# A change to a kernel

A Trainium2 kernel in Tile for eight cores. Each change is traced through the code before it is run; then its result is given, and at the end why.

## The inputs

From the reference program:

~~~python
kernel_name = 'mk_decoder_preln_d1_seqx_r8_3f6fa4'
~~~

The reference program's inputs, by name, type and shape, before any split over the cores:

~~~text
x: bfloat16 [16, 256, 128]
ctx_1024: bfloat16 [16, 64, 128]
L0_attn_Wq: bfloat16 [128, 128]
L0_attn_Wk: bfloat16 [128, 128]
L0_attn_Wv: bfloat16 [128, 128]
L0_attn_Wo: bfloat16 [128, 128]
L0_attn_gamma: bfloat16 [128]
L0_attn_beta: bfloat16 [128]
L0_xattn_Wk: bfloat16 [128, 128]
L0_xattn_Wv: bfloat16 [128, 128]
L0_xattn_bv: bfloat16 [128]
L0_xattn_Wq: bfloat16 [128, 128]
L0_xattn_bq: bfloat16 [128]
L0_xattn_Wo: bfloat16 [128, 128]
L0_xattn_bo: bfloat16 [128]
L0_ffn_Wr: bfloat16 [128, 8]
L0_ffn_br: bfloat16 [8]
L0_ffn_W1: bfloat16 [8, 128, 512]
L0_ffn_b1: bfloat16 [8, 512]
L0_ffn_W2: bfloat16 [8, 512, 128]
L0_ffn_b2: bfloat16 [8, 128]
~~~

## The kernel

This version passes the check below.

~~~python
import math
from concourse import mybir
from concourse.masks import make_identity
BF = mybir.dt.bfloat16
F32 = mybir.dt.float32
ALU = mybir.AluOpType
ACT = mybir.ActivationFunctionType
AX = mybir.AxisListType
_C8 = ("core_a", "core_b", "hbm")
def input_shard_spec():
    return {"x": (_C8, None, None), "ctx_1024": (_C8, None, None)}
def kernel(tc, ins, outs):
    nc = tc.nc
    out = outs[0]
    from contextlib import ExitStack
    with ExitStack() as es:
        const = es.enter_context(tc.sbuf_pool(name="const", bufs=1))
        work = es.enter_context(tc.sbuf_pool(name="work", bufs=2))
        hp = es.enter_context(tc.sbuf_pool(name="hp", bufs=6))
        psb = es.enter_context(tc.psum_pool(name="psb", bufs=2))
        psa = es.enter_context(tc.psum_pool(name="psa", bufs=2))
        psm = es.enter_context(tc.psum_pool(name="psm", bufs=1))
        turn = [0]
        def mmb(b):
            def alloc(shape, dt=F32):
                return psm.tile(shape, dt, name="mm%d" % b, tag="mm%d" % b, bufs=1)
            return alloc
        def mm(shape, dt=F32):
            turn[0] ^= 1
            return mmb(turn[0])(shape, dt)
        def acc(shape, dt=F32):
            return psa.tile(shape, dt, name="acc", tag="acc")
        def vcopy(o, i):
            nc.vector.tensor_copy(o, i)
        def acopy(o, i):
            nc.scalar.copy(o, i)
        ident = const.tile([128, 128], BF, name="ident")
        make_identity(nc, ident[:])
        ones = const.tile([1, 128], BF, name="ones")
        nc.vector.memset(ones[:], 1.0)
        eps = const.tile([128, 1], F32, name="eps")
        nc.vector.memset(eps[:], 1e-5)
        vxs = [const.tile([128, 2, 16, 9], BF, name="vx%d" % b) for b in range(2)]
        xn3 = const.tile([128, 4, 128], BF, name="xn3")
        for b in range(2):
            nc.vector.memset(vxs[b][:, :, :, 8:9], 1.0)
        nc.vector.memset(xn3[:, :, 0:1], 1.0)
        vo = const.tile([128, 129], BF, name="vo")
        nc.vector.memset(vo[:, 128:129], 1.0)
        with tc.block(schedule_with_timeline_sim=True):
            x_sb = const.tile([128, 4, 128], BF, name="x_sb")
            nc.sync.dma_start(
                out=x_sb[:].rearrange("q (b i) d -> q b (i d)", i=2), in_=ins["x"].rearrange("b (q i) d -> q b (i d)", i=2)
            )
            wraw = {}
            def load_w(k, eng):
                wt = const.tile([128, 128], BF, name="raw_" + k)
                eng.dma_start(out=wt[:], in_=ins["L0_" + k][:, :])
                wraw[k] = wt
            load_w("attn_Wk", nc.scalar)
            load_w("attn_Wq", nc.sync)
            load_w("attn_Wv", nc.scalar)
            load_w("xattn_Wv", nc.scalar)
            nc.scalar.preload_act_table_set("natural_log_exp_and_others")
            ctx_sb = const.tile([128, 128], BF, name="ctx_sb")
            nc.sync.dma_start(out=ctx_sb[:], in_=ins["ctx_1024"].rearrange("b s d -> (b s) d"))
            load_w("xattn_Wk", nc.sync)
            load_w("xattn_Wq", nc.sync)
            load_w("attn_Wo", nc.sync)
            load_w("xattn_Wo", nc.sync)
            def colvec(k):
                t = const.tile([128, 1], BF, name="c_" + k)
                nc.gpsimd.dma_start(out=t[:], in_=ins["L0_" + k].rearrange("(p o) -> p o", o=1))
                return t
            gam = colvec("attn_gamma")
            bet = colvec("attn_beta")
            bq = colvec("xattn_bq")
            bv = colvec("xattn_bv")
            bo = const.tile([1, 128], BF, name="bo")
            nc.gpsimd.dma_start(out=bo[:], in_=ins["L0_xattn_bo"].rearrange("(o p) -> o p", o=1))
            w1 = const.tile([128, 8, 512], BF, name="w1")
            w1r = const.tile([128, 8, 512], BF, name="w1r")
            w2 = const.tile([128, 8, 4, 128], BF, name="w2")
            wr = const.tile([128, 8], BF, name="wr")
            wrr = const.tile([128, 8], BF, name="wrr")
            b2 = const.tile([8, 128], BF, name="b2")
            nc.sync.dma_start(out=wr[:], in_=ins["L0_ffn_Wr"][:, :])
            nc.sync.dma_start(out=wrr[:], in_=ins["L0_ffn_Wr"][0:1, :].to_broadcast([128, 8]))
            nc.sync.dma_start(out=b2[:], in_=ins["L0_ffn_b2"][:, :])
            for h in range(2):
                s = slice(4 * h, 4 * h + 4)
                nc.sync.dma_start(out=w1[:, s, :], in_=ins["L0_ffn_W1"][s].rearrange("e d f -> d e f"))
                nc.sync.dma_start(
                    out=w1r[:, s, :], in_=ins["L0_ffn_W1"][s, 0:1].rearrange("e d f -> d e f").to_broadcast([128, 4, 512])
                )
                nc.sync.dma_start(out=w2[:, s, :, :], in_=ins["L0_ffn_W2"][s].rearrange("e (p k) d -> p e k d", k=4))
            hm = const.tile([128, 4], F32, name="hm")
            nc.vector.tensor_reduce(hm[:], ident[:].rearrange("p (g j w) -> p j g w", g=4, j=4), axis=AX.XY, op=ALU.add)
            pts = [const.tile([128, 2, 512], BF, name="pt%d" % n) for n in range(10)]
            for pt in pts:
                nc.gpsimd.memset(pt[:, :, 0:128], 0.0)
            kdiv = const.tile([128, 8], F32, name="kdiv")
            for k in range(8):
                nc.gpsimd.memset(kdiv[:, k : k + 1], 1.0 / (k + 1))
            mhalf = const.tile([128, 2], F32, name="mhalf")
            nc.gpsimd.memset(mhalf[:], -0.5)
            smask = const.tile([128, 32], F32, name="smask")
            nc.gpsimd.memset(smask[:], 1.0)
            nc.gpsimd.memset(smask[:, 0::8], 0.0)
            cmat = const.tile([128, 128], BF, name="cmat")
            nc.vector.tensor_scalar(cmat[:], ident[:], -1.0 / 128.0, None, op0=ALU.add)
            gamf = const.tile([128, 1], F32, name="gamf")
            nc.gpsimd.tensor_copy(gamf[:], gam[:])
            def big2w(shape, dt):
                return psb.tile(shape, dt, name="big", tag="big")
            def transposed(src, pool=mm):
                p = pool([128, 128], BF)
                nc.tensor.transpose(p[:], src, ident[:])
                return p
            def wT(k, perm=False, ev=vcopy, pool=mm):
                p = transposed(wraw[k][:], pool)
                t = const.tile([128, 128], BF, name="T_" + k)
                if perm:
                    ev(t[:].rearrange("p (h d) -> p h d", h=16), p[:].rearrange("p (d h) -> p h d", h=16))
                else:
                    ev(t[:], p[:])
                return t
            def stats(src, name, pool=False):
                st = work.tile([128, 2, 6], F32, name="st_" + name)
                mv = work.tile([128, 2, 2], F32, name="mv_" + name)
                rs = work.tile([128, 2], F32, name="rs_" + name)
                for i in range(2):
                    nc.vector.bn_stats(st[:, i, :], src(i))
                    nc.vector.bn_aggr(mv[:, i, :], st[:, i, :])
                if not pool:
                    nc.scalar.activation(rs[:], mv[:, :, 1], ACT.Ln, bias=eps[:])
                    nc.scalar.activation(rs[:], rs[:], ACT.Exp, scale=-0.5)
                else:
                    ve = work.tile([128, 2], F32, name="ve_" + name)
                    nc.vector.tensor_scalar(ve[:], mv[:, :, 1], 1e-5, None, op0=ALU.add)
                    nc.gpsimd.tensor_tensor(rs[:], ve[:], mhalf[:], op=ALU.pow)
                return mv, rs
            def apply_ln(dst, src, mv, rs, i):
                nc.vector.tensor_scalar(dst, src, mv[:, i, 0:1], rs[:, i : i + 1], op0=ALU.subtract, op1=ALU.mult)
            def to_T(srcs, name, mm, ev=vcopy):
                dst = work.tile([128, 256], BF, name="T_" + name)
                p = mm([128, 256], BF)
                for i in range(2):
                    nc.tensor.transpose(p[:, i * 128 : (i + 1) * 128], srcs(i), ident[:])
                ev(dst[:], p[:])
                return dst
            W = {}
            kTs, qms, vlast = {}, {}, {}
            def ln1(b):
                xn1 = work.tile([128, 2, 128], BF, name="xn1")
                mv, rs = stats(lambda i: x_sb[:, 2 * b + i, :], "x1")
                for i in range(2):
                    apply_ln(xn1[:, i, :], x_sb[:, 2 * b + i, :], mv, rs, i)
                dst = work.tile([128, 256], BF, name="T_x1")
                p = mm([128, 2, 128], BF)
                for i in range(2):
                    nc.tensor.transpose(p[:, i, :], xn1[:, i, :], ident[:])
                vcopy(dst[:].rearrange("d (q i) -> d i q", i=2), p[:])
                return dst
            def qkv_proj(b, xT):
                kT = work.tile([128, 256], BF, name="kT")
                qm = work.tile([128, 4, 256], BF, name="qm")
                pk = mm([128, 256])
                nc.tensor.matmul(pk[:], lhsT=W["kT"][:], rhs=xT[:], start=True, stop=True)
                pq = mm([128, 256])
                nc.tensor.matmul(pq[:], lhsT=W["qT"][:], rhs=xT[:], start=True, stop=True)
                vcopy(kT[:], pk[:])
                if b == 0:
                    nc.scalar.activation(qm[:, 0, :], pq[:], ACT.Copy, scale=hm[:, 0:1])
                for j in range(1 if b == 0 else 0, 4):
                    nc.vector.tensor_scalar(qm[:, j, :], pq[:], hm[:, j : j + 1], None, op0=ALU.mult)
                pv = acc([128, 2, 128])
                for t in range(2):
                    nc.tensor.matmul(pv[:, t, :], lhsT=xT[:, t * 128 : (t + 1) * 128], rhs=W["vT"][:], start=True, stop=True)
                vlast[b] = nc.vector.tensor_copy(vxs[b][:, :, :, 0:8], pv[:].rearrange("p t (h d) -> p t h d", d=8))
                kTs[b], qms[b] = kT, qm
            def attn(b, hooks=()):
                kT, qm, vx = kTs[b], qms[b], vxs[b]
                pv = acc([128, 2, 16, 9])
                hooks = list(hooks)
                scs = {}
                def scores(n):
                    jj, gg = n // 2, (n % 2) * 2
                    sc = psb.tile([128, 2, 512], F32, name="big", tag="big")
                    for u in range(2):
                        r = slice(32 * (gg + u), 32 * (gg + u) + 32)
                        nc.tensor.matmul(sc[:, u, 0:128], lhsT=kT[r, 128:256], rhs=qm[r, jj, 128:256], start=True, stop=True)
                        nc.tensor.matmul(sc[:, u, 128:384], lhsT=kT[r, 0:128], rhs=qm[r, jj, 0:256], start=True, stop=True)
                    scs[n] = sc
                scores(0)
                scores(1)
                for n in range(8):
                    jj, gg = n // 2, (n % 2) * 2
                    sc = scs.pop(n)
                    pt = pts[(8 * b + n) % len(pts)]
                    nc.scalar.activation(pt[:, :, 128:512], sc[:, :, 0:384], ACT.Exp, scale=1.0 / math.sqrt(8.0))
                    dg = pt[:, :, 128:384].rearrange("p u (c t) -> p u c t", c=2)
                    nc.gpsimd.affine_select(
                        out=dg, in_=dg, pattern=[[0, 2], [0, 2], [1, 128]], compare_op=ALU.is_ge,
                        fill=0.0, base=0, channel_multiplier=-1,
                    )
                    if n + 2 < 8:
                        scores(n + 2)
                    if hooks:
                        hooks.pop(0)()
                    for u in range(2):
                        h = 4 * (gg + u) + jj
                        for i in range(2):
                            nc.tensor.matmul(pv[:, i, h, :], lhsT=pt[:, u, 256 + i : 512 : 2], rhs=vx[:, 0, h, :], start=True, stop=False)
                            nc.tensor.matmul(pv[:, i, h, :], lhsT=pt[:, u, i:256:2], rhs=vx[:, 1, h, :], start=False, stop=True)
                assert not hooks
                rsum = work.tile([128, 2, 16, 1], F32, name="rsum")
                qkv = work.tile([128, 2, 128], BF, name="qkv")
                nc.vector.reciprocal(rsum[:], pv[:, :, :, 8:9])
                norm = nc.vector.tensor_tensor(
                    qkv[:].rearrange("p i (h d) -> p i h d", d=8), pv[:, :, :, 0:8], rsum[:].to_broadcast([128, 2, 16, 8]), op=ALU.mult
                )
                return qkv, norm
            sc2 = 1.0 / math.sqrt(128.0)
            def chain(b, qkv):
                mm = mmb(b)
                qT = to_T(lambda i: qkv[:, i, :], "q", mm)
                mv, rs = stats(lambda i: qkv[:, i, :], "q", pool=(b == 1))
                x2 = work.tile([128, 2, 128], F32, name="x2")
                p = mm([128, 2, 128])
                for i in range(2):
                    nc.tensor.matmul(p[:, i, :], lhsT=qT[:, i * 128 : (i + 1) * 128], rhs=W["wc"][:], start=True, stop=True)
                for i in range(2):
                    nc.vector.scalar_tensor_tensor(
                        x2[:, i, :], p[:, i, :], rs[:, i : i + 1], W["xb"][:, 2 * b + i, :], op0=ALU.mult, op1=ALU.add
                    )
                mv, rs = stats(lambda i: x2[:, i, :], "x2", pool=(b == 1))
                xn2 = work.tile([128, 2, 128], BF, name="xn2")
                for i in range(2):
                    apply_ln(xn2[:, i, :], x2[:, i, :], mv, rs, i)
                xn2T = to_T(lambda i: xn2[:, i, :], "x2", mm)
                r = slice(b * 64, b * 64 + 64)
                p = mm([128, 256])
                nc.tensor.matmul(p[r, :], lhsT=W["A"][:, r], rhs=xn2T[:], start=True, stop=True)
                px = work.tile([128, 256], BF, name="px")
                nc.scalar.activation(px[r, :], p[r, :], ACT.Exp, scale=sc2, bias=W["cb"][r, :])
                x3 = work.tile([128, 2, 128], F32, name="x3")
                pv = mm([128, 2, 129])
                for i in range(2):
                    nc.tensor.matmul(pv[:, i, :], lhsT=px[r, i * 128 : (i + 1) * 128], rhs=vo[r, :], start=True, stop=True)
                rx = work.tile([128, 2, 1], F32, name="rx")
                nc.vector.reciprocal(rx[:], pv[:, :, 128:129])
                for i in range(2):
                    nc.vector.scalar_tensor_tensor(x3[:, i, :], pv[:, i, 0:128], rx[:, i, :], x2[:, i, :], op0=ALU.mult, op1=ALU.add)
                mv, rs = stats(lambda i: x3[:, i, :], "x3", pool=(b == 1))
                for i in range(2):
                    nc.vector.tensor_scalar(
                        xn3[:, 2 * b + i, 1:128], x3[:, i, 1:128], mv[:, i, 0:1], rs[:, i : i + 1], op0=ALU.subtract, op1=ALU.mult
                    )
                xn3T = to_T(lambda i: xn3[:, 2 * b + i, :], "x3", mm)
                return x3, xn3T
            def gates(b, xn3T):
                mm = mmb(b)
                pr = mm([128, 2, 8])
                for i in range(2):
                    nc.tensor.matmul(pr[:, i, :], lhsT=xn3T[:, i * 128 : (i + 1) * 128], rhs=wr[:], start=True, stop=True)
                sh = [128, 2, 8]
                v = nc.vector
                zs = work.tile(sh, F32, name="zs")
                for i in range(2):
                    v.max(zs[:, i, :], pr[:, i, :])
                cz = work.tile([128, 2, 2, 8], F32, name="cz")
                cs = work.tile([128, 2, 2, 8], F32, name="cs")
                zo = work.tile(sh, F32, name="zo")
                top = zs[:, :, 0:1].to_broadcast(sh)
                v.tensor_tensor(cz[:, 0], zs[:], top, op=ALU.subtract)
                v.tensor_tensor(cz[:, 1], cz[:, 0], cz[:, 0], op=ALU.mult)
                v.tensor_tensor(zo[:], pr[:], top, op=ALU.subtract)
                v.tensor_tensor_scan(
                    cs[:].rearrange("p q i k -> p (q i k)"), smask[:], cz[:].rearrange("p q i k -> p (q i k)"), 0.0, op0=ALU.mult, op1=ALU.add
                )
                kd = kdiv[:].rearrange("p (o k) -> p o k", o=1).to_broadcast(sh)
                mean = work.tile(sh, F32, name="mean")
                dk = work.tile(sh, F32, name="dk")
                dl = work.tile(sh, F32, name="dl")
                v.tensor_tensor(mean[:], cs[:, 0], kd, op=ALU.mult)
                v.scalar_tensor_tensor(dk[:], cs[:, 1], -4.0, kd, op0=ALU.add, op1=ALU.mult)
                v.tensor_tensor(dl[:], mean[:], mean[:], op=ALU.mult)
                v.tensor_tensor(dl[:], dl[:], dk[:], op=ALU.subtract)
                v.tensor_scalar(dl[:], dl[:], 1e-18, None, op0=ALU.max)
                nc.scalar.activation(dl[:], dl[:], ACT.Ln)
                nc.scalar.activation(dl[:], dl[:], ACT.Exp, scale=0.5)
                tau = work.tile(sh, F32, name="tau")
                sup = work.tile(sh, F32, name="sup")
                ts = work.tile([128, 2, 1], F32, name="ts")
                v.tensor_tensor(tau[:], mean[:], dl[:], op=ALU.subtract)
                v.tensor_tensor(sup[:], tau[:], cz[:, 0], op=ALU.is_le)
                v.scalar_tensor_tensor(sup[:], tau[:], 4.0, sup[:], op0=ALU.add, op1=ALU.mult)
                v.tensor_reduce(ts[:, :, 0], sup[:], axis=AX.X, op=ALU.max)
                v.scalar_tensor_tensor(zo[:], zo[:], 4.0, ts[:].to_broadcast(sh), op0=ALU.add, op1=ALU.subtract)
                v.scalar_tensor_tensor(zo[:], zo[:], 0.0, zo[:], op0=ALU.max, op1=ALU.mult)
                v.tensor_reduce(ts[:, :, 0], zo[:], axis=AX.X, op=ALU.add)
                v.reciprocal(ts[:], ts[:])
                g = work.tile(sh, F32, name="g")
                gb = work.tile(sh, BF, name="gb")
                v.tensor_tensor(zo[:], zo[:], ts[:].to_broadcast(sh), op=ALU.mult)
                v.scalar_tensor_tensor(g[:], zo[:], 1e-9, zo[:], op0=ALU.is_gt, op1=ALU.mult)
                nc.gpsimd.tensor_copy(gb[:], g[:])
                pg = mm([8, 256], BF)
                for i in range(2):
                    nc.tensor.transpose(pg[:, i * 128 : (i + 1) * 128], gb[:, i, :], ident[:])
                gT = work.tile([8, 256], BF, name="gT")
                vcopy(gT[:], pg[:])
                return g, gT
            def ffn(b, x3, xn3T, g, gT, on_dve):
                ygs = []
                y = None
                part = work.tile([128, 2, 128], F32, name="part")
                ob = work.tile([128, 256], BF, name="ob")
                for e in range(8):
                    ph = psb.tile([128, 4, 256], F32, name="big", tag="big")
                    for k in range(4):
                        nc.tensor.matmul(ph[:, k, :], lhsT=w1[:, e, k::4], rhs=xn3T[:], start=True, stop=True)
                    ht = hp.tile([128, 4, 256], BF, name="ht", tag="ht", bufs=12)
                    if e in on_dve:
                        nc.vector.tensor_scalar(ht[:], ph[:], 0.0, None, op0=ALU.max)
                    else:
                        nc.scalar.activation(ht[:], ph[:], ACT.Relu)
                    if e == 6:
                        p = acc([128, 2, 128])
                        for n in range(6):
                            nc.tensor.matmul(
                                p[:].rearrange("p i d -> p (i d)"), lhsT=ident[:], rhs=ygs[n // 2][:, n % 2].rearrange("p i d -> p (i d)"),
                                start=(n == 0), stop=(n == 5),
                            )
                            if n == 0:
                                for i in range(2):
                                    nc.tensor.matmul(p[:, i, :], lhsT=gT[:, i * 128 : (i + 1) * 128], rhs=b2[:], start=False, stop=False)
                        nc.vector.tensor_tensor(part[:], p[:], x3[:], op=ALU.add)
                    if e % 2 == 0 or e >= 6:
                        y = acc([128, 2, 2, 128] if e < 6 else [128, 1, 2, 128])
                    yy = y[:, e % 2] if e < 6 else y[:, 0]
                    for i in range(2):
                        for k in range(4):
                            nc.tensor.matmul(
                                yy[:, i, :], lhsT=ht[:, k, i * 128 : (i + 1) * 128], rhs=w2[:, e, k, :], start=(k == 0), stop=(k == 3)
                            )
                    if e >= 6:
                        for i in range(2):
                            dst = part[:, i, :] if e == 6 else ob[:, i * 128 : (i + 1) * 128]
                            nc.vector.scalar_tensor_tensor(
                                dst, yy[:, i, :], g[:, i, e : e + 1], part[:, i, :], op0=ALU.mult, op1=ALU.add
                            )
                    elif e % 2 == 1:
                        yg = hp.tile([128, 2, 2, 128], BF, name="yg", tag="yg", bufs=6)
                        gv = g[:, :, e - 1 : e + 1].rearrange("p i e -> p e i").unsqueeze(3).to_broadcast([128, 2, 2, 128])
                        nc.vector.tensor_tensor(yg[:], y[:], gv, op=ALU.mult)
                        ygs.append(yg)
                    yield ob
            W["kT"] = wT("attn_Wk", ev=acopy)
            W["qT"] = wT("attn_Wq", ev=acopy)
            xT0 = ln1(0)
            W["vT"] = wT("attn_Wv", perm=True)
            qkv_proj(0, xT0)
            xT1 = ln1(1)
            def big2():
                return psb.tile([128, 4, 128], BF, name="big", tag="big")
            wk2T = const.tile([128, 4, 128], BF, name="wk2T")
            p = big2()
            for n, src in enumerate([ctx_sb, wraw["xattn_Wk"], wraw["xattn_Wv"], wraw["xattn_Wo"]]):
                nc.tensor.transpose(p[:, n, :], src[:], ident[:])
            acopy(wk2T[:], p[:])
            ctxT, k2T, v2T, o2T = (wk2T[:, n, :] for n in range(4))
            woT_f = const.tile([128, 128], BF, name="woT_f")
            woT = const.tile([128, 128], BF, name="woT")
            p = transposed(wraw["attn_Wo"][:], big2w)
            acopy(woT_f[:], p[:])
            nc.scalar.activation(woT[:], p[:], ACT.Copy, scale=gamf[:])
            p = acc([128, 2, 128])
            nc.tensor.matmul(p[:, 0, :], lhsT=k2T, rhs=ctxT, start=True, stop=True)
            nc.tensor.matmul(p[:, 1, :], lhsT=v2T, rhs=ctxT, start=True, stop=True)
            kpT = const.tile([128, 128], BF, name="kpT")
            vT2 = const.tile([128, 128], BF, name="vT2")
            acopy(kpT[:], p[:, 0, :])
            nc.vector.tensor_scalar(vT2[:], p[:, 1, :], bv[:], None, op0=ALU.add)
            betb = const.tile([128, 128], BF, name="betb")
            nc.gpsimd.tensor_copy(betb[:], bet[:].to_broadcast([128, 128]))
            def prep_A():
                p = mm([128, 129])
                nc.tensor.matmul(p[:, 0:128], lhsT=wraw["xattn_Wq"][:], rhs=kpT[:], start=True, stop=True)
                nc.tensor.matmul(p[:, 128:129], lhsT=kpT[:], rhs=bq[:], start=True, stop=True)
                W["A"] = const.tile([128, 128], BF, name="A")
                vcopy(W["A"][:], p[:, 0:128])
                W["cb"] = const.tile([128, 1], F32, name="cb")
                nc.vector.tensor_scalar(W["cb"][:], p[:, 128:129], sc2, None, op0=ALU.mult)
            def prep_o():
                p = mm([128, 2, 128])
                nc.tensor.matmul(p[:, 0, :], lhsT=cmat[:], rhs=woT[:], start=True, stop=True)
                nc.tensor.matmul(p[:, 1, :], lhsT=betb[:], rhs=woT_f[:], start=True, stop=True)
                W["wc"] = const.tile([128, 128], BF, name="wc")
                vcopy(W["wc"][:], p[:, 0, :])
                W["xb"] = const.tile([128, 4, 128], F32, name="xb")
                nc.vector.tensor_tensor(W["xb"][:], p[:, 1, :].unsqueeze(1).to_broadcast([128, 4, 128]), x_sb[:], op=ALU.add)
            def prep_vo():
                p = mm([128, 128])
                nc.tensor.matmul(p[:], lhsT=vT2[:], rhs=o2T, start=True, stop=False)
                nc.tensor.matmul(p[:], lhsT=ones[:], rhs=bo[:], start=False, stop=True)
                vcopy(vo[:, 0:128], p[:])
            def fold_wr():
                with tc.issue_after(vlast[1].ins):
                    nc.vector.tensor_tensor(wr[:], wr[:], wrr[:], op=ALU.subtract)
                nc.sync.dma_start(out=wr[0:1], in_=ins["L0_ffn_br"].rearrange("(o p) -> o p", o=1))
            qkv0, norm0 = attn(0, [lambda: None, lambda: qkv_proj(1, xT1), prep_o, prep_A, prep_vo, fold_wr])
            def fold_w1(es):
              with tc.issue_after(norm0.ins):
                for e in es:
                    nc.vector.tensor_tensor(w1[:, e, :], w1[:, e, :], w1r[:, e, :], op=ALU.subtract)
                if es[-1] % 4 == 3:
                    s = slice(es[-1] - 3, es[-1] + 1)
                    nc.sync.dma_start(out=w1[0:1, s], in_=ins["L0_ffn_b1"][s].rearrange("(o e) f -> o e f", o=1))
            x3_0, xn3T_0 = chain(0, qkv0)
            gates0 = gates(0, xn3T_0)
            qkv1, _ = attn(1, [lambda: fold_w1((0, 1)), lambda: fold_w1((2, 3)), lambda: fold_w1((4, 5)), lambda: fold_w1((6, 7))])
            x3_1, xn3T_1 = chain(1, qkv1)
            gates1 = gates(1, xn3T_1)
            for ob0 in ffn(0, x3_0, xn3T_0, *gates0, ()):
                pass
            steps1 = ffn(1, x3_1, xn3T_1, *gates1, (6,))
            for _ in range(3):
                next(steps1)
        every = const.tile([128, 8, 2, 256], BF, name="every")
        with tc.collective(replica_groups=[list(range(8))], shared_outs=[every[:]], sems=2) as cc:
            def send(b, ob):
                cc.remote_dma_broadcast_einops(every[:, :, b, :], ob[:], remote_sem=cc.sems[b], repeat="R p f -> S p R f")
            def store(b):
                cc.wait_inc(cc.sems[b], 16, acquire=[every[:]])
                nc.sync.dma_start(out=out.rearrange("(r b) (q i) d -> b q r (i d)", r=8, i=2)[b], in_=every[:, :, b, :])
            send(0, ob0)
            with tc.block(schedule_with_timeline_sim=True):
                for ob1 in steps1:
                    pass
            store(0)
            send(1, ob1)
            store(1)
~~~

## The check

Each version is built for the chip and then run in the instruction-level simulator with its race detector on. The run must end, and the outputs must be finite and agree with the reference within bounds. A version can fail by a data race, a semaphore race, a deadlock, NaN or inf, wrong values, a read of memory that it has not written, or a refusal by the build. The simulator fills memory that was never written with NaN and refuses most reads of bytes that still belong to an earlier tile. Tile gives a tile its slot at its first write; tiles of one tag take their slots in the order in which the code first writes them, while other ready work may be reordered; a deadlock over slots is found when the kernel is built. The race detector takes semaphore waits and drains, with what follows from them, as order. Queue order serves between TensorE's matmuls and transposes, except in the row-tile case below; on another engine it does not order a compute instruction's write after an earlier compute instruction's read, whatever the distance. It also counts as data races, when nothing orders them, two engines on one PSUM bank and 32-partition quadrant, reads included; two matmuls from different row tiles of one tiling mode into one bank and quadrant; and two Pool instructions in which different Q7 cores both read or both write the same 16 partitions, the cores being counted from each operand's start partition. A wait on an engine's compute instruction covers its earlier compute instructions. Most reads of SBUF or PSUM bytes last written under another tensor's name are refused, padding included.

## Change 1, to the kernel above

~~~diff
--- before.py
+++ after.py
@@ -49,9 +49,8 @@
         nc.vector.memset(vo[:, 128:129], 1.0)
         with tc.block(schedule_with_timeline_sim=True):
             x_sb = const.tile([128, 4, 128], BF, name="x_sb")
-            nc.sync.dma_start(
-                out=x_sb[:].rearrange("q (b i) d -> q b (i d)", i=2), in_=ins["x"].rearrange("b (q i) d -> q b (i d)", i=2)
-            )
+            for g in range(2):
+                nc.sync.dma_start(out=x_sb[:, 2 * g : 2 * g + 2, :], in_=ins["x"][:, 128 * g : 128 * g + 128, :].rearrange("b q d -> q b d"))
             wraw = {}
             def load_w(k, eng):
                 wt = const.tile([128, 128], BF, name="raw_" + k)
@@ -96,9 +95,6 @@
                 nc.sync.dma_start(out=w2[:, s, :, :], in_=ins["L0_ffn_W2"][s].rearrange("e (p k) d -> p e k d", k=4))
             hm = const.tile([128, 4], F32, name="hm")
             nc.vector.tensor_reduce(hm[:], ident[:].rearrange("p (g j w) -> p j g w", g=4, j=4), axis=AX.XY, op=ALU.add)
-            pts = [const.tile([128, 2, 512], BF, name="pt%d" % n) for n in range(10)]
-            for pt in pts:
-                nc.gpsimd.memset(pt[:, :, 0:128], 0.0)
             kdiv = const.tile([128, 8], F32, name="kdiv")
             for k in range(8):
                 nc.gpsimd.memset(kdiv[:, k : k + 1], 1.0 / (k + 1))
@@ -109,8 +105,8 @@
             nc.gpsimd.memset(smask[:, 0::8], 0.0)
             cmat = const.tile([128, 128], BF, name="cmat")
             nc.vector.tensor_scalar(cmat[:], ident[:], -1.0 / 128.0, None, op0=ALU.add)
-            gamf = const.tile([128, 1], F32, name="gamf")
-            nc.gpsimd.tensor_copy(gamf[:], gam[:])
+            betb = const.tile([128, 128], BF, name="betb")
+            nc.gpsimd.tensor_copy(betb[:], bet[:].to_broadcast([128, 128]))
             def big2w(shape, dt):
                 return psb.tile(shape, dt, name="big", tag="big")
             def transposed(src, pool=mm):
@@ -156,76 +152,84 @@
                 mv, rs = stats(lambda i: x_sb[:, 2 * b + i, :], "x1")
                 for i in range(2):
                     apply_ln(xn1[:, i, :], x_sb[:, 2 * b + i, :], mv, rs, i)
-                dst = work.tile([128, 256], BF, name="T_x1")
-                p = mm([128, 2, 128], BF)
-                for i in range(2):
-                    nc.tensor.transpose(p[:, i, :], xn1[:, i, :], ident[:])
-                vcopy(dst[:].rearrange("d (q i) -> d i q", i=2), p[:])
-                return dst
-            def qkv_proj(b, xT):
-                kT = work.tile([128, 256], BF, name="kT")
+                return to_T(lambda i: xn1[:, i, :], "x1", mm)
+            def qkv_proj(g, xT):
+                kT = work.tile([128, 2, 128], BF, name="kT")
                 qm = work.tile([128, 4, 256], BF, name="qm")
+                qb = work.tile([128, 256], BF, name="qb")
                 pk = mm([128, 256])
                 nc.tensor.matmul(pk[:], lhsT=W["kT"][:], rhs=xT[:], start=True, stop=True)
                 pq = mm([128, 256])
                 nc.tensor.matmul(pq[:], lhsT=W["qT"][:], rhs=xT[:], start=True, stop=True)
-                vcopy(kT[:], pk[:])
-                if b == 0:
+                vcopy(kT[:].rearrange("p b t -> p (b t)"), pk[:])
+                if g == 0:
                     nc.scalar.activation(qm[:, 0, :], pq[:], ACT.Copy, scale=hm[:, 0:1])
-                for j in range(1 if b == 0 else 0, 4):
-                    nc.vector.tensor_scalar(qm[:, j, :], pq[:], hm[:, j : j + 1], None, op0=ALU.mult)
+                vcopy(qb[:], pq[:])
+                for j in range(1 if g == 0 else 0, 4):
+                    nc.vector.tensor_scalar(qm[:, j, :], qb[:], hm[:, j : j + 1], None, op0=ALU.mult)
                 pv = acc([128, 2, 128])
-                for t in range(2):
-                    nc.tensor.matmul(pv[:, t, :], lhsT=xT[:, t * 128 : (t + 1) * 128], rhs=W["vT"][:], start=True, stop=True)
-                vlast[b] = nc.vector.tensor_copy(vxs[b][:, :, :, 0:8], pv[:].rearrange("p t (h d) -> p t h d", d=8))
-                kTs[b], qms[b] = kT, qm
-            def attn(b, hooks=()):
-                kT, qm, vx = kTs[b], qms[b], vxs[b]
+                for b in range(2):
+                    nc.tensor.matmul(pv[:, b, :], lhsT=xT[:, b * 128 : (b + 1) * 128], rhs=W["vT"][:], start=True, stop=True)
+                vlast[g] = nc.vector.tensor_copy(vxs[g][:, :, :, 0:8], pv[:].rearrange("p t (h d) -> p t h d", d=8))
+                kTs[g], qms[g] = kT, qm
+            def attn(g, hooks=()):
                 pv = acc([128, 2, 16, 9])
                 hooks = list(hooks)
                 scs = {}
+                if g == 0:
+                    steps = [[(4 * v + j, b, 0) for v in range(4) for b in range(2)] for j in range(4)]
+                else:
+                    steps = [
+                        [(4 * (2 * w + v) + j, b, s) for v in range(2) for s in (1, 0) for b in range(2)] for j in range(4) for w in range(2)
+                    ]
                 def scores(n):
-                    jj, gg = n // 2, (n % 2) * 2
-                    sc = psb.tile([128, 2, 512], F32, name="big", tag="big")
-                    for u in range(2):
-                        r = slice(32 * (gg + u), 32 * (gg + u) + 32)
-                        nc.tensor.matmul(sc[:, u, 0:128], lhsT=kT[r, 128:256], rhs=qm[r, jj, 128:256], start=True, stop=True)
-                        nc.tensor.matmul(sc[:, u, 128:384], lhsT=kT[r, 0:128], rhs=qm[r, jj, 0:256], start=True, stop=True)
+                    sc = psb.tile([128, 2, 4, 128], F32, name="big", tag="big")
+                    for at in range(4):
+                        for u in range(2):
+                            h, b, s = steps[n][4 * u + at]
+                            r = slice(32 * (h // 4), 32 * (h // 4) + 32)
+                            nc.tensor.matmul(
+                                sc[:, u, at, :], lhsT=kTs[s][r, b, :], rhs=qms[g][r, h % 4, b * 128 : (b + 1) * 128], start=True, stop=True
+                            )
                     scs[n] = sc
                 scores(0)
                 scores(1)
-                for n in range(8):
-                    jj, gg = n // 2, (n % 2) * 2
-                    sc = scs.pop(n)
-                    pt = pts[(8 * b + n) % len(pts)]
-                    nc.scalar.activation(pt[:, :, 128:512], sc[:, :, 0:384], ACT.Exp, scale=1.0 / math.sqrt(8.0))
-                    dg = pt[:, :, 128:384].rearrange("p u (c t) -> p u c t", c=2)
-                    nc.gpsimd.affine_select(
-                        out=dg, in_=dg, pattern=[[0, 2], [0, 2], [1, 128]], compare_op=ALU.is_ge,
-                        fill=0.0, base=0, channel_multiplier=-1,
-                    )
-                    if n + 2 < 8:
-                        scores(n + 2)
+                for n in range(len(steps)):
+                    pt = hp.tile([128, 2, 4, 128], BF, name="pt", tag="pt", bufs=8)
+                    nc.scalar.activation(pt[:], scs.pop(n)[:], ACT.Exp, scale=1.0 / math.sqrt(8.0))
+                    for u in range(2):
+                        dg = pt[:, u] if g == 0 else pt[:, u, 0:2]
+                        nc.gpsimd.affine_select(
+                            out=dg, in_=dg, pattern=[[0, 4 if g == 0 else 2], [1, 128]], compare_op=ALU.is_ge,
+                            fill=0.0, base=0, channel_multiplier=-1,
+                        )
                     if hooks:
                         hooks.pop(0)()
+                    if n + 2 < len(steps):
+                        scores(n + 2)
                     for u in range(2):
-                        h = 4 * (gg + u) + jj
-                        for i in range(2):
-                            nc.tensor.matmul(pv[:, i, h, :], lhsT=pt[:, u, 256 + i : 512 : 2], rhs=vx[:, 0, h, :], start=True, stop=False)
-                            nc.tensor.matmul(pv[:, i, h, :], lhsT=pt[:, u, i:256:2], rhs=vx[:, 1, h, :], start=False, stop=True)
+                        if g == 0:
+                            for at in range(4):
+                                h, b, s = steps[n][4 * u + at]
+                                nc.tensor.matmul(pv[:, b, h, :], lhsT=pt[:, u, at, :], rhs=vxs[0][:, b, h, :], start=True, stop=True)
+                        else:
+                            h = steps[n][4 * u][0]
+                            for b in range(2):
+                                nc.tensor.matmul(pv[:, b, h, :], lhsT=pt[:, u, 2 + b, :], rhs=vxs[0][:, b, h, :], start=True, stop=False)
+                                nc.tensor.matmul(pv[:, b, h, :], lhsT=pt[:, u, b, :], rhs=vxs[1][:, b, h, :], start=False, stop=True)
                 assert not hooks
                 rsum = work.tile([128, 2, 16, 1], F32, name="rsum")
                 qkv = work.tile([128, 2, 128], BF, name="qkv")
                 nc.vector.reciprocal(rsum[:], pv[:, :, :, 8:9])
-                norm = nc.vector.tensor_tensor(
+                nc.vector.tensor_tensor(
                     qkv[:].rearrange("p i (h d) -> p i h d", d=8), pv[:, :, :, 0:8], rsum[:].to_broadcast([128, 2, 16, 8]), op=ALU.mult
                 )
-                return qkv, norm
+                return qkv
             sc2 = 1.0 / math.sqrt(128.0)
             def chain(b, qkv):
                 mm = mmb(b)
                 qT = to_T(lambda i: qkv[:, i, :], "q", mm)
-                mv, rs = stats(lambda i: qkv[:, i, :], "q", pool=(b == 1))
+                mv, rs = stats(lambda i: qkv[:, i, :], "q", pool=True)
                 x2 = work.tile([128, 2, 128], F32, name="x2")
                 p = mm([128, 2, 128])
                 for i in range(2):
@@ -234,25 +238,27 @@
                     nc.vector.scalar_tensor_tensor(
                         x2[:, i, :], p[:, i, :], rs[:, i : i + 1], W["xb"][:, 2 * b + i, :], op0=ALU.mult, op1=ALU.add
                     )
-                mv, rs = stats(lambda i: x2[:, i, :], "x2", pool=(b == 1))
+                mv, rs = stats(lambda i: x2[:, i, :], "x2", pool=True)
                 xn2 = work.tile([128, 2, 128], BF, name="xn2")
                 for i in range(2):
                     apply_ln(xn2[:, i, :], x2[:, i, :], mv, rs, i)
                 xn2T = to_T(lambda i: xn2[:, i, :], "x2", mm)
-                r = slice(b * 64, b * 64 + 64)
-                p = mm([128, 256])
-                nc.tensor.matmul(p[r, :], lhsT=W["A"][:, r], rhs=xn2T[:], start=True, stop=True)
-                px = work.tile([128, 256], BF, name="px")
-                nc.scalar.activation(px[r, :], p[r, :], ACT.Exp, scale=sc2, bias=W["cb"][r, :])
+                p = mm([128, 128])
+                for i in range(2):
+                    r = slice(64 * i, 64 * i + 64)
+                    nc.tensor.matmul(p[r, :], lhsT=W["A"][:, r], rhs=xn2T[:, i * 128 : (i + 1) * 128], start=True, stop=True)
+                px = work.tile([128, 128], BF, name="px")
+                nc.scalar.activation(px[:], p[:], ACT.Exp, scale=sc2, bias=W["cb"][:])
                 x3 = work.tile([128, 2, 128], F32, name="x3")
                 pv = mm([128, 2, 129])
                 for i in range(2):
-                    nc.tensor.matmul(pv[:, i, :], lhsT=px[r, i * 128 : (i + 1) * 128], rhs=vo[r, :], start=True, stop=True)
+                    r = slice(64 * i, 64 * i + 64)
+                    nc.tensor.matmul(pv[:, i, :], lhsT=px[r, :], rhs=vo[r, :], start=True, stop=True)
                 rx = work.tile([128, 2, 1], F32, name="rx")
                 nc.vector.reciprocal(rx[:], pv[:, :, 128:129])
                 for i in range(2):
                     nc.vector.scalar_tensor_tensor(x3[:, i, :], pv[:, i, 0:128], rx[:, i, :], x2[:, i, :], op0=ALU.mult, op1=ALU.add)
-                mv, rs = stats(lambda i: x3[:, i, :], "x3", pool=(b == 1))
+                mv, rs = stats(lambda i: x3[:, i, :], "x3", pool=True)
                 for i in range(2):
                     nc.vector.tensor_scalar(
                         xn3[:, 2 * b + i, 1:128], x3[:, i, 1:128], mv[:, i, 0:1], rs[:, i : i + 1], op0=ALU.subtract, op1=ALU.mult
@@ -375,7 +381,7 @@
             woT = const.tile([128, 128], BF, name="woT")
             p = transposed(wraw["attn_Wo"][:], big2w)
             acopy(woT_f[:], p[:])
-            nc.scalar.activation(woT[:], p[:], ACT.Copy, scale=gamf[:])
+            nc.vector.tensor_scalar(woT[:], p[:], gam[:], None, op0=ALU.mult)
             p = acc([128, 2, 128])
             nc.tensor.matmul(p[:, 0, :], lhsT=k2T, rhs=ctxT, start=True, stop=True)
             nc.tensor.matmul(p[:, 1, :], lhsT=v2T, rhs=ctxT, start=True, stop=True)
@@ -383,8 +389,6 @@
             vT2 = const.tile([128, 128], BF, name="vT2")
             acopy(kpT[:], p[:, 0, :])
             nc.vector.tensor_scalar(vT2[:], p[:, 1, :], bv[:], None, op0=ALU.add)
-            betb = const.tile([128, 128], BF, name="betb")
-            nc.gpsimd.tensor_copy(betb[:], bet[:].to_broadcast([128, 128]))
             def prep_A():
                 p = mm([128, 129])
                 nc.tensor.matmul(p[:, 0:128], lhsT=wraw["xattn_Wq"][:], rhs=kpT[:], start=True, stop=True)
@@ -405,22 +409,22 @@
                 p = mm([128, 128])
                 nc.tensor.matmul(p[:], lhsT=vT2[:], rhs=o2T, start=True, stop=False)
                 nc.tensor.matmul(p[:], lhsT=ones[:], rhs=bo[:], start=False, stop=True)
-                vcopy(vo[:, 0:128], p[:])
+                vlast["vo"] = nc.vector.tensor_copy(vo[:, 0:128], p[:])
             def fold_wr():
                 with tc.issue_after(vlast[1].ins):
                     nc.vector.tensor_tensor(wr[:], wr[:], wrr[:], op=ALU.subtract)
                 nc.sync.dma_start(out=wr[0:1], in_=ins["L0_ffn_br"].rearrange("(o p) -> o p", o=1))
-            qkv0, norm0 = attn(0, [lambda: None, lambda: qkv_proj(1, xT1), prep_o, prep_A, prep_vo, fold_wr])
             def fold_w1(es):
-              with tc.issue_after(norm0.ins):
+              with tc.issue_after(vlast["vo"].ins):
                 for e in es:
                     nc.vector.tensor_tensor(w1[:, e, :], w1[:, e, :], w1r[:, e, :], op=ALU.subtract)
                 if es[-1] % 4 == 3:
                     s = slice(es[-1] - 3, es[-1] + 1)
                     nc.sync.dma_start(out=w1[0:1, s], in_=ins["L0_ffn_b1"][s].rearrange("(o e) f -> o e f", o=1))
+            qkv0 = attn(0, [lambda: None, lambda: qkv_proj(1, xT1), prep_o, lambda: (prep_A(), prep_vo())])
             x3_0, xn3T_0 = chain(0, qkv0)
             gates0 = gates(0, xn3T_0)
-            qkv1, _ = attn(1, [lambda: fold_w1((0, 1)), lambda: fold_w1((2, 3)), lambda: fold_w1((4, 5)), lambda: fold_w1((6, 7))])
+            qkv1 = attn(1, [fold_wr] + [lambda n=n: fold_w1((n, n + 1)) for n in (0, 2, 4, 6)])
             x3_1, xn3T_1 = chain(1, qkv1)
             gates1 = gates(1, xn3T_1)
             for ob0 in ffn(0, x3_0, xn3T_0, *gates0, ()):
@@ -428,13 +432,13 @@
             steps1 = ffn(1, x3_1, xn3T_1, *gates1, (6,))
             for _ in range(3):
                 next(steps1)
-        every = const.tile([128, 8, 2, 256], BF, name="every")
+        every = const.tile([128, 2, 8, 256], BF, name="every")
         with tc.collective(replica_groups=[list(range(8))], shared_outs=[every[:]], sems=2) as cc:
             def send(b, ob):
-                cc.remote_dma_broadcast_einops(every[:, :, b, :], ob[:], remote_sem=cc.sems[b], repeat="R p f -> S p R f")
+                cc.remote_dma_broadcast_einops(every[:, b], ob[:], remote_sem=cc.sems[b], repeat="R p f -> S p R f")
             def store(b):
                 cc.wait_inc(cc.sems[b], 16, acquire=[every[:]])
-                nc.sync.dma_start(out=out.rearrange("(r b) (q i) d -> b q r (i d)", r=8, i=2)[b], in_=every[:, :, b, :])
+                nc.sync.dma_start(out=out[:, 128 * b : 128 * b + 128, :].rearrange("e q d -> q e d"), in_=every[:, b].rearrange("q r (i d) -> q (r i) d", i=2))
             send(0, ob0)
             with tc.block(schedule_with_timeline_sim=True):
                 for ob1 in steps1:
~~~

### Trace

1. The hunks in the diff's order.
   - The `x_sb` load: two DMAs, one per sequence half `g`; slots `2g, 2g+1` now hold examples 0 and 1 of half `g`.
   - `pts` and its memsets go; `gamf` goes; `betb` moves up.
   - `ln1`: plain `to_T` instead of the interleaving copy.
   - `qkv_proj`: new SBUF copy `qb`; `kT` becomes [128, 2, 128].
   - `attn`: new `steps` lists, score tile [128, 2, 4, 128] F32 (tag `big`), `pt` from `hp` with 8 slots, masks per `u`, hooks before `scores(n + 2)`.
   - `chain`: `pool=True` everywhere; the cross-attention is split by example into 64-row halves of `p`, `px` and `pv`.
   - `woT` moves to VectorE with the bf16 scalar `gam`.
   - `fold_wr` moves from the hooks of `attn(0)` to those of `attn(1)`; `fold_w1` follows `vlast["vo"]`.
   - `every` becomes [128, 2, 8, 256]; send and store follow.

2. Input layout. For g=0 the DMA writes `x_sb[:, 0:2, :]` from `x[:, 0:128, :]` as q, b, d; for g=1 it writes slots 2 and 3 from rows 128 to 255. Each core has 2 examples of 256 rows, so all four slots are written before `ln1` reads them. The output matches: 8 ranks × 2 examples give `(r i)` = 16 = `e`, and half `b` goes to rows `128*b` on.

3. Are the moved operands legal? `gam` is a [128, 1] bf16 scalar; the Trainium skill's VectorE page allows a pointer scalar of its own dtype, and `woT` reads one PSUM tensor. `betb` reads `bet`, whose DMA is issued earlier. Both close here.

4. Space and slots. Ten `pts` of 2048 bytes go (20 KiB); eight `pt` slots of 2 × 4 × 128 × 2 = 2048 bytes come (16 KiB); `qb` adds 2 × 512 bytes. SBUF shrinks. The score tile is 2 × 4 × 128 × 4 = 4096 bytes, two banks as before, so PSUM stays at 4 + 2 + 2 banks. Each `pt` is released by its own PV matmuls, and no later slot is needed to reach them. No slot cycle appears.

5. Hook order. `attn(0)` has 4 steps and 4 hooks, so `assert not hooks` holds. Hook 1 runs `qkv_proj(1, xT1)`, setting `kTs[1]`, `vxs[1]` and `vlast[1]`; hook 3 sets `vlast["vo"]`. `attn(1)` has 8 steps and 5 hooks. Every name exists before use.

6. Causality and coverage of `pt`. At g=0 all four blocks of each `u` are diagonal and the mask covers all four. At g=1, `s in (1, 0)` puts the diagonal blocks at `at` 0 and 1, and `pt[:, u, 0:2]` masks those. PV for g=1 uses `2 + b` with `vxs[0]` and `b` with `vxs[1]`, which agrees. The Exp writes all of `pt`, so the zeroed border is no longer needed.

7. Which row tiles write each score bank? `sc[:, u]` is 4 × 128 × 4 = 2048 bytes, exactly one bank per `u`. The stationary operand is `kTs[s][r, b, :]` with `r = slice(32 * (h // 4), ...)`, so K=32 and the row tile is `h // 4`; M=128, so all four quadrants are written.
   - g=0, n=0: `steps[0]` for j=0 is (0,0,0), (0,1,0), (4,0,0), (4,1,0), (8,0,0), (8,1,0), (12,0,0), (12,1,0).
   - u=0, at=0 and 1: h=0, rows 0–31, bank A. u=0, at=2 and 3: h=4, rows 32–63, bank A again.
   - u=1: h=8, rows 64–95, then h=12, rows 96–127, both in bank B.
   - j=3 is the same with heads 3, 7, 11, 15.

   The replaced code took `32 * (gg + u)`, one row group per bank.

8. Does anything order the row groups? The issue order is A/row 0, B/row 64, A/row 0, B/row 64, A/row 32, B/row 96, and so on. Between the last row-0 matmul into A and the first row-32 matmul into A there is only one matmul on TensorE. Tile inserts no semaphore between these two TensorE instructions, which write one tile. The Trainium skill's page on PSUM says different row tiles cannot access one bank at the same time and that software must synchronise them; writes to one bank and quadrant from different row tiles of one tiling mode raised the collision error. The tensor engine page's row tiling lets such matmuls run concurrently. The check counts exactly this pair as a race, disjoint columns notwithstanding. The suspicion stands, at the first `scores(0)`.

9. The g=1 steps by the same test: j=0, w=0 gives u=0 heads 0,0,0,0 (rows 0–31) and u=1 heads 4 (rows 32–63). Each bank has one row group, so that branch is clean; the fault lies in the g=0 list.

10. `chain`. `p[r, :]` with `lhsT=W["A"][:, r]` has K=128 and writes disjoint quadrants 0–63 and 64–127 (column tiles), which is allowed; `px` is written fully before it is read. Next, `pv` is 2 × 129 × 4 = 1032 bytes, one bank; i=0 contracts rows 0–63 and i=1 rows 64–127, both with M=128 into that bank. These are two row tiles of the 64-row mode, back to back, with no wait. A second fault of the same kind, later in time.

11. `fold_wr` against its reader. `gates(0, xn3T_0)` is an ordinary function and emits `rhs=wr[:]` at once; `attn(1, [fold_wr] + ...)` follows in the code. So the gate matmul for half 0 reads `wr` before `wrr` is subtracted and before row 0 receives `L0_ffn_br`; Tile keeps that order as write after read. `xn3[:, :, 0:1]` is 1.0, so half 0's logits lack the bias and the fold. Those are finite wrong gates for half of every output. `fold_w1` still precedes both `ffn` calls.

12. Masks on Pool: the two `affine_select` calls per step touch the same partitions with the same cores and disjoint bytes, so no cross-core overlap arises. `pool=True` uses `mhalf` and the existing `pow` form.

13. Ranking. The score matmuls of `attn(0)` collide by row tile in one bank on any schedule, since nothing but queue order separates them, and they run early. The `pv` pair repeats it. The unfolded `wr` would give wrong values, but those are seen only when outputs are compared. The forecast is a data race reported at the first score tile.

Verdict before the run: it fails with a data race (chance of passing: 3 in 100).

### Result

The version failed with a data race.

~~~text
concourse.bass_interp.WorkerRaceCondition: Worker process crashed during simulation: 1 (exit code 1), 2 (exit code 1), 3 (exit code 1), 4 (exit code 1), 5 (exit code 1), 6 (exit code 1), 7 (exit code 1), 8 (exit code 1)
Worker 1 raised bass_rust.PsumBankConflict: PSUM bank conflict (core 0): PE WRITE(big_281) and the earlier PE WRITE(big_281) both use PSUM bank 2, partitions 0-31, and nothing orders them: the earlier instruction is PE instruction #42 and engine PE is only synchronized with PE instructions through #24. PSUM collision: two Tensor Engine matmuls from different row tiles (stationary operands at SBUF partitions 0 and 32, tiling mode 32x128) write the same PSUM bank quadrant (partitions 0-127 and 0-127) without ordering. The PE array runs different row tiles of one tiling mode concurrently; on trn2 [cut]
Prior Instruction I-284 :  PE Matmult out=[dt.float32@big_281_set+128:[[1024, 128], [1, 128]]] in=[dt.bfloat16@qm_227_set+128:[[1024, 32], [1, 128]], dt.bfloat16@kT_226_set+128:[[256, 32], [1, 128]]] start_tensor_calc=True stop_tensor_calc=True tile_size=(32, 128) tile_position=(0, 0) ldweights=False  layer=timed_kernel
Current Instruction I-286 :  PE Matmult out=[dt.float32@big_281_set+256:[[1024, 128], [1, 128]]] in=[dt.bfloat16@qm_227_set+32768:[[1024, 32], [1, 128]], dt.bfloat16@kT_226_set+8192:[[256, 32], [1, 128]]] start_tensor_calc=True stop_tensor_calc=True tile_size=(32, 128) tile_position=(32, 0) ldweights=False  layer=timed_kernel
Prior Instruction Traceback:
File "kernel.py", line 424, in kernel
qkv0 = attn(0, [lambda: None, lambda: qkv_proj(1, xT1), prep_o, lambda: (prep_A(), prep_vo())])
File "kernel.py", line 195, in attn
scores(0)
File "kernel.py", line 191, in scores
nc.tensor.matmul(
Current Instruction Traceb
~~~

## Trying a fix

Steps 7 and 8 found it: `big_281` at +128 (I-284, row tile 0) and +256 (I-286, row tile 32) share bank 2. Each `sc[:, u]` needs one row group. Steps 10 and 11 name further faults: `pv` needs ordering between row tiles; `fold_wr` must precede `gates(0, ...)`.

~~~diff
--- before.py
+++ after.py
@@ -178,5 +178,7 @@
                 scs = {}
                 if g == 0:
-                    steps = [[(4 * v + j, b, 0) for v in range(4) for b in range(2)] for j in range(4)]
+                    steps = [
+                        [(4 * (2 * w + v) + 2 * j + k, b, 0) for v in range(2) for k in range(2) for b in range(2)] for j in range(2) for w in range(2)
+                    ]
                 else:
                     steps = [
@@ -251,12 +253,11 @@
                 nc.scalar.activation(px[:], p[:], ACT.Exp, scale=sc2, bias=W["cb"][:])
                 x3 = work.tile([128, 2, 128], F32, name="x3")
-                pv = mm([128, 2, 129])
+                rx = work.tile([128, 2, 1], F32, name="rx")
                 for i in range(2):
                     r = slice(64 * i, 64 * i + 64)
-                    nc.tensor.matmul(pv[:, i, :], lhsT=px[r, :], rhs=vo[r, :], start=True, stop=True)
-                rx = work.tile([128, 2, 1], F32, name="rx")
-                nc.vector.reciprocal(rx[:], pv[:, :, 128:129])
-                for i in range(2):
-                    nc.vector.scalar_tensor_tensor(x3[:, i, :], pv[:, i, 0:128], rx[:, i, :], x2[:, i, :], op0=ALU.mult, op1=ALU.add)
+                    pv = mm([128, 129])
+                    nc.tensor.matmul(pv[:], lhsT=px[r, :], rhs=vo[r, :], start=True, stop=True)
+                    nc.vector.reciprocal(rx[:, i, :], pv[:, 128:129])
+                    nc.vector.scalar_tensor_tensor(x3[:, i, :], pv[:, 0:128], rx[:, i, :], x2[:, i, :], op0=ALU.mult, op1=ALU.add)
                 mv, rs = stats(lambda i: x3[:, i, :], "x3", pool=True)
                 for i in range(2):
@@ -422,8 +423,8 @@
                     s = slice(es[-1] - 3, es[-1] + 1)
                     nc.sync.dma_start(out=w1[0:1, s], in_=ins["L0_ffn_b1"][s].rearrange("(o e) f -> o e f", o=1))
-            qkv0 = attn(0, [lambda: None, lambda: qkv_proj(1, xT1), prep_o, lambda: (prep_A(), prep_vo())])
+            qkv0 = attn(0, [lambda: None, lambda: qkv_proj(1, xT1), prep_o, lambda: (prep_A(), prep_vo(), fold_wr())])
             x3_0, xn3T_0 = chain(0, qkv0)
             gates0 = gates(0, xn3T_0)
-            qkv1 = attn(1, [fold_wr] + [lambda n=n: fold_w1((n, n + 1)) for n in (0, 2, 4, 6)])
+            qkv1 = attn(1, [lambda n=n: fold_w1((n, n + 1)) for n in (0, 2, 4, 6)])
             x3_1, xn3T_1 = chain(1, qkv1)
             gates1 = gates(1, xn3T_1)
~~~

Each score bank now takes heads of one row group, and the four steps still cover 16 heads times 2 examples. The two `pv` tiles share one slot, so the second matmul waits for VectorE's reads of the first; each is read before the next is written, so no slot cycle or extra bank arises. `fold_wr` runs after `vlast[1]` is set and before the gates. What remains is a hidden fault in the new layouts, which the recount does not show. Chance of passing: 85 in 100.

The patched version passed the check.

The run confirms that with the three hunks together the version passes; it was not run on a chip. The score regrouping cures the reported fault without added waits. The `pv` and `fold_wr` edits mend what steps 10 and 11 found, but no run tested either alone. In `chain`, the `pv` matmul for `i` = 1 now waits for VectorE's reads of the first, so the two can no longer overlap. The regrouped attention stays.

## Why change 1 failed

The deciding rule, in the message and on the Trainium skill's PSUM page: different row tiles of one tiling mode may not write one bank and quadrant unordered, disjoint columns included. TensorE queue order does not serve here. The replaced code was protected by giving each bank one row group. A chip would be harmed: that page measured error 1004 at four or more fp32 columns per matmul; these write 128.

The trace in hindsight. Steps 7 and 8 decided it, with the right pair, bank sharing and rule. The failing run stopped before it reached step 10's second collision or step 11's unfolded `wr`. The same rule supports the one, and the order of the calls in the code supports the other; the patched version mends both, though no run showed either fault.

Step 1 is wrong on one detail: `pv` in `chain` is not split into 64-row halves, since each `pv[:, i, :]` spans all 128 partitions and only its operands `px[r, :]` and `vo[r, :]` are halves, as step 10 has it.

To carry over. When a change regroups small-K matmuls into shared PSUM tiles, list for each bank the start partitions of the stationary operands: two row groups of one tiling mode in one bank and quadrant need an order other than the TensorE queue.
